# A change to a kernel

A Trainium2 kernel in raw Bass for eight cores. Each change is traced through the code before it is run; then its result is given, and at the end why.

## The inputs

From the reference program:

~~~python
kernel_name = 'mk_recurrent_d1_jaxref_r8_6a5a20'
~~~

The reference program's inputs, by name, type and shape, before any split over the cores:

~~~text
L0_attn_hidden_states: float32 [4, 1024, 256]
L0_attn_Wq: float32 [256, 2048]
L0_attn_bq: float32 [2048]
L0_attn_Wcmp: float32 [256, 1]
L0_attn_bcmp: float32 [1]
L0_attn_Wk: float32 [256, 128]
L0_attn_bk: float32 [128]
L0_attn_Wv: float32 [256, 128]
L0_attn_bv: float32 [128]
L0_attn_Wlk: float32 [256, 2048]
L0_attn_blk: float32 [2048]
L0_attn_Wlv: float32 [256, 2048]
L0_attn_blv: float32 [2048]
L0_attn_qn_w: float32 [128]
L0_attn_kn_w: float32 [128]
L0_attn_Wo: float32 [2048, 256]
L0_attn_bo: float32 [256]
L0_ffn_W1: float32 [1024, 256]
L0_ffn_W2: float32 [256, 1024]
L0_ffn_W3: float32 [1024, 256]
~~~

## The kernel

This version passes the check below. Parts that the changes do not touch are left out, as marked.

~~~python
from contextlib import ExitStack
import concourse.bass as bass
from concourse import mybir
F32, F16, BF16 = mybir.dt.float32, mybir.dt.float16, mybir.dt.bfloat16
ALU, ACT, AX = mybir.AluOpType, mybir.ActivationFunctionType, mybir.AxisListType
B, S, HID, NH, D, FF = 4, 1024, 256, 16, 128, 1024
CORES = 8
PARTS = CORES // B
P = 128
RATIO, TOPK = 4, 8
HALF = D // 4
ROT = 2 * HALF
KC = HID // P
NT = S // P
OWN = S // PARTS
QT = OWN // P
KVR = OWN + P
KT = KVR // P
C = S // RATIO
CT = P // RATIO
# ... lines 21 to 27 left out
FC = FF // P
W = 512
TILES = NH * QT
HG = W // D
# ... lines 32 to 35 left out
RMS_EPS, LN_EPS, DEN_MIN = 1e-6, 1e-5, 1e-9
NEG = -1e30
PICKED = 1e30
FWHT_SCALE = float(FF) ** -0.5
EXP = ACT.Exp
# ... lines 41 to 49 left out
CS, CS_COLS = layout((("ident", P), ("keep", P), ("next", P), ("group", CT), ("had", P), ("natural", C // P * C)))
BF, BF_COLS = layout((("ident", P), ("mask_l", 2 * 2 * P), ("mask_s", MS[QT])))
ET = C // P
# ... lines 53 to 70 left out
PROJ, TURN, VAL, HAD, FFU, DOWN, WOUT = range(7)
HALVES = 2
HW = OWN // HALVES
HT = HW // P
FILL = 5
STEPS = {HAD: (38, 39, 40, 41), DOWN: (50, 54, 57, 60),
# ... lines 77 to 83 left out
def timetable():
    jobs = {m: [] for m in range(START, LAST)}
    for n, (_, _, _, ready) in enumerate(CHAIN):
        for kind, m in ((TURN, ready), (PROJ, ready - AHEAD["project"])):
# ... lines 88 to 94 left out
    for kind, steps in STEPS.items():
        for n, m in enumerate(steps):
            jobs[m].append((kind, n))
    jobs[START] = [(PROJ, 0), (PROJ, 1), (FFU, 0), (FFU, 1), (FFU, 2), (TURN, 0), (TURN, 1), (PROJ, 2), (FFU, 3),
                   (FFU, 4), (TURN, 2), (PROJ, 3), (PROJ, 4), (PROJ, 5)]
    return jobs
JOBS = timetable()
ORDER = [j for m in sorted(JOBS) for j in JOBS[m]]
PLACE = {j: n for n, j in enumerate(ORDER)}
def up_of(n):
    side, r = divmod(n, HALVES * FC // 2)
    return r // (FC // 2), side * (FC // 2) + r % (FC // 2)
def units_at(task, m):
    return [n for n, c in enumerate(CHAIN) if c[3] - AHEAD[task] == m]
def program(nc, x, xown, wqkv, qkb, wo, w1t, w3t, w2t, small, consts, spread, tables, masks, out):
    ctx = ExitStack()
    with ctx:
        def sb(name, shape, dt):
            return ctx.enter_context(nc.sbuf_tensor(name, shape, dt))
        def bank(name):
# ... lines 115 to 121 stand in the diff
        uph, upl = sb("uph", [P, 2, KC, FF // 2], F16), sb("upl", [P, 2, KC, FF // 2], F16)
        xio = stg[0][:, 0:QT * HID].rearrange("p (t h) -> p t h", t=QT)
        f_z = stg[0][:, QT * HID:2 * QT * HID].rearrange("p (t h) -> p t h", t=QT)
        gate = stg[1][:, 0:QT * HID].rearrange("p (t h) -> p t h", t=QT)
        sums = sb("sums", [P, QT, HID], F32)
# ... lines 127 to 135 left out
        xnh, xnl = sb("xnh", [P, KC, KVR], F16), sb("xnl", [P, KC, KVR], F16)
        xqh, xql = sb("xqh", [P, KC, OWN], F16), sb("xql", [P, KC, OWN], F16)
        xqf = sb("xqf", [P, KC, OWN], F32)
        wst = sb("wst", [P, 3, KC, W], F32)
        wch, wcl = sb("wch", [P, 2, 3, KC, W], F16), sb("wcl", [P, 2, 3, KC, W], F16)
        qkb_in = sb("qkb_in", [P, 2, W], F32)
        bvh = sb("bvh", [P, NH], F32)
        qh, ql = sb("qh", [P, 2, HG, P], F16), sb("ql", [P, 2, HG, P], F16)
        kh, kl = sb("kh", [P, HG, KVR], F16), sb("kl", [P, HG, KVR], F16)
        vf = sb("vf", [P, KT, HG, D], F32)
        YB, SB, FB = 5, 2, 4
        y = sb("y", [P, YB, HG, D], F32)
        sq = sb("sq", [P, SB, HG, D], F32)
        ss = sb("ss", [P, FB, HG], F32)
        rk = sb("rk", [P, FB, HG], F32)
        rot1, rot2 = sb("rot1", [P, HG, ROT], F32), sb("rot2", [P, HG, 2, HALF], F32)
# ... lines 152 to 161 stand in the diff
        early, _ = layout((("x", NT * HID), ("dot", 2 * HID), ("bd", NT * CT), ("ent", KC * C), ("lw", RATIO * NT),
                           ("lg", NT), ("gm", NT), ("gs", NT), ("gr", NT), ("spread", RATIO * P)))
# ... lines 164 to 170 stand in the diff
        xrow = scrap("x").rearrange("p (t h) -> p t h", t=NT)
        angles = scrap("tables").rearrange("p (t a d) -> p t a d", t=TAB, a=3)
        c_dot, c_lg = scrap("dot").rearrange("p (b h) -> p b h", b=2), scrap("lg")
# ... lines 174 to 178 left out
        by_tile = "p (e d) -> p e d"
        c_y, c_sq, c_t1, c_t2 = (scrap(n).rearrange(by_tile, e=ET) for n in ("y", "sq", "t1", "t2"))
        c_s, c_r = scrap("s"), scrap("r")
        ckh, ckl = sb("ckh", [P, C], F16), sb("ckl", [P, C], F16)
# ... lines 183 to 195 stand in the diff
        def par(name, rows=slice(0, P)):
            a, b = SM[name]
            return sml[rows, a:b]
        def cst(name, rows=slice(0, P)):
            a, b = CS[name]
            return cs[rows, a:b]
        ident, keep, following = cst("ident"), cst("keep"), cst("next")
        natural = cst("natural").rearrange("p (e c) -> p e c", e=ET)
# ... lines 204 to 209 left out
        SC = [bank("score0"), bank("score1"), bank("score2")]
        T = bank("turn")
        X = bank("context")
        LG, WT = slice(0, RATIO * NT), slice(RATIO * NT, RATIO * NT + NT)
        late_in = sem("late_in")
        consts_in, small_in, tables_in, spread_in, masks_in = (
            sem("consts_in"), sem("small_in"), sem("tables_in"), sem("spread_in"), sem("masks_in"))
        x_in = [sem("x_in0"), sem("x_in1")]
        w_in = [sem("wq_in"), sem("wk_in"), sem("wv_in")]
        b_in = [sem("bq_in"), sem("bk_in")]
# ... lines 220 to 227 stand in the diff
        ln_stats, ln_aggr, ln_log, ln_rstd, xn_rows = (
            sem("ln_stats"), sem("ln_aggr"), sem("ln_log"), sem("ln_rstd"), sem("xn_rows"))
        xt_done, xth_done, xtl_done = sem("xt_done"), sem("xth_done"), sem("xtl_done")
        xqt_done, xqh_done, xqf_done, xql_done = sem("xqt_done"), sem("xqh_done"), sem("xqf_done"), sem("xql_done")
        lg_done, lt_done, c_step, lw_sub, lw_exp, lw_done, wt_done, bd_done, ent_done, ent_copied = (
            sem("lg_done"), sem("lt_done"), sem("c_step"), sem("lw_sub"), sem("lw_exp"), sem("lw_done"),
            sem("wt_done"), sem("bd_done"), sem("ent_done"), sem("ent_copied"))
        cv_rows, cv_turned, cv_done = sem("cv_rows"), sem("cv_turned"), sem("cv_done")
        ckv_done, ck_sq, ck_log, ck_rstd, ck_step, ck_turned, ckh_done, comp_done = (
            sem("ckv_done"), sem("ck_sq"), sem("ck_log"), sem("ck_rstd"), sem("ck_step"), sem("ck_turned"),
            sem("ckh_done"), sem("comp_done"))
        w_hi = [sem("wq_hi"), sem("wk_hi"), sem("wv_hi")]
        w_lo = [sem("wq_lo"), sem("wk_lo"), sem("wv_lo")]
        proj_done, biased, squared, summed = sem("proj_done"), sem("biased"), sem("squared"), sem("summed")
        fac_log, fac_done, q_negated = sem("fac_log"), sem("fac_done"), sem("q_negated")
        rot_parts, rotated, k_scaled = sem("rot_parts"), sem("rotated"), sem("k_scaled")
        hi_done, lo_done, v_done = sem("hi_done"), sem("lo_done"), sem("v_done")
        scores_done, top8_done, locmax_done, max_done, exp_done = (
            sem("scores_done"), sem("top8_done"), sem("locmax_done"), sem("max_done"),
            sem("exp_done"))
        sum_sel, den_done, sel_done, p_ready, turned, pt_ready, pv_done, ctx_done = (
            sem("sum_sel"), sem("den_done"), sem("sel_done"), sem("p_ready"), sem("turned"), sem("pt_ready"),
            sem("pv_done"), sem("ctx_done"))
        th_done, gate_done, hid_done = sem("th_done"), sem("gate_done"), sem("hid_done")
# ... lines 252 to 254 left out
        def bank_of(kind, n):
            return J[PLACE[kind, n] % len(J)]
# ... lines 257 to 267 left out
        QUERY_BANK = (SC[2], X)
# ... lines 269 to 336 left out
        def _(pool):
# ... lines 338 to 341 left out
            def rotate(n):
# ... lines 343 to 347 left out
                of = y[:, n % YB, :, :]
# ... lines 349 to 360 left out
            def k_scale(n):
                pool.wait_ge(fac_done, n + 1)
                pool.wait_ge(rotated, n + 1)
                to = y[:, n % YB, :, :]
                pool.tensor_tensor(to, to, per_head(rk[:, n % FB, :]), ALU.mult).then_inc(k_scaled, 1)
            def scale(m):
                q, g, t, h = split_tile(m)
                if q and SEEN[t] < CHUNKS[t] * P:
                    pool.wait_ge(turned, m - HG + 1)
                    pool.memset(prob[:, h, SEEN[t]:CHUNKS[t] * P], 0.0)
                pool.wait_ge(sel_done, m + 1)
                by_itself(pool)
                pool.tensor_scalar(prob[:, h, C:W], prob[:, h, C:W], rden[:, h, 1:2], 1.0,
                                   ALU.mult, ALU.mult).then_inc(p_ready, 1)
            def up_low(s):
                n, k = divmod(s, KC)
                pool.wait_ge(up_hi, s + 1)
                pool.tensor_tensor(upl[:, n, k, :], (w1f, w3f)[n][:, k, FF // 2:FF], uph[:, n, k, :],
                                   ALU.subtract).then_inc(up_lo, 1)
            def output_low(g):
                pool.wait_ge(wo_hi, g + 1)
                heads = slice(g * HG, g * HG + HG)
                pool.tensor_tensor(wo_halves[g][:, 1, :, :], wof[:, heads, :], wo_halves[g][:, 0, :, :],
                                   ALU.subtract).then_inc(wo_lo, 1)
            def context_low(q):
                pool.wait_ge(ctx_hi, q + 1)
                if q >= 2:
# ... lines 388 to 393 stand in the diff
                pool.wait_ge(s_done, (NG - 2) * QT + t + 1)
                pool.tensor_tensor(sums[:, t, :], sums[:, t, :], gate[:, t, :], ALU.mult).then_inc(z_done, 1)
                pool.wait_ge(z_done, t + 1)
                pool.tensor_tensor(xio[:, t, :], xio[:, t, :], sums[:, t, :], ALU.add).then_inc(base_done, 1)
            def hadamard_stage(n, minus):
                src, dst = stg[n % 2], stg[1 - n % 2]
                r = (1 << n) * HID
# ... lines 401 to 406 left out
                if minus:
                    pool.tensor_tensor(o[:, :, 1, :], a[:, :, 0, :], a[:, :, 1, :], ALU.subtract).then_inc(had_step, 1)
                else:
                    pool.tensor_tensor(o[:, :, 0, :], a[:, :, 0, :], a[:, :, 1, :], ALU.add).then_inc(had_step, 1)
            def rope_tables(first, of, count, w, ws, done):
                at = slice(first, first + count)
# ... lines 413 to 416 left out
                cos = angles[:, of:of + count, 0:1, :].broadcast_to(four)
                pool.tensor_tensor(tabc[:, at, 0:ROT].rearrange("p t (a d) -> p t a d", a=2), cos, by_row(w),
                                   ALU.mult).then_inc(done, 1)
                pool.tensor_tensor(tabs[:, at, :].rearrange("p t (a d) -> p t a d", a=2), angles[:, of:of + count, 1:3, :],
                                   by_row(ws), ALU.mult).then_inc(done, 1)
            pool.memset(eps_c[:, 0:1], LN_EPS)
            pool.memset(eps_c[:, 1:2], RMS_EPS)
            pool.memset(eps_c[:, 2:3], RMS_EPS * D).then_inc(set_done, 1)
# ... lines 425 to 430 stand in the diff
            pool.wait_ge(small_in, 16)
            rope_tables(TAB_K, 0, KT + ET, "kw", "kws", tabk_ready)
            rotate(0)
            rotate(1)
            k_scale(0)
            k_scale(1)
# ... lines 437 to 448 stand in the diff
                for n in units_at("scale", m):
                    if CHAIN[n][0] == KEY:
                        k_scale(n)
                for n in units_at("rotate", m):
                    rotate(n)
                for (a, k), at in SPLIT_HI.items():
# ... lines 455 to 460 stand in the diff
                    output_low(WO_STEPS.index(m))
                if m in CONTEXT_STEPS:
                    context_low(CONTEXT_STEPS[m])
                if m in BUTTERFLY_STEPS:
                    hadamard_stage(*divmod(BUTTERFLY_STEPS.index(m), 2))
                if m in BASE_STEPS:
                    base(BASE_STEPS.index(m))
        @block.scalar
        def _(act):
            def weights_high(g, a, k):
                act.wait_ge(w_in[a], 16 * (g + 1))
                if g >= 2:
                    last = PLACE[VAL, (g - 1) * KT - 1] if a == 2 else PLACE[PROJ, UNIT[(QRY, KEY)[a], g - 2, (QT - 1, KT - 1)[a]]]
                    act.wait_ge(proj_done, last + 1)
                act.activation(wch[:, g % 2, a, k, :], wst[:, a, k, :], ACT.Copy).then_inc(w_hi[a], 1)
# ... lines 476 to 481 left out
            def v_rows(n):
                act.wait_ge(proj_done, PLACE[VAL, n] + 1)
                g, j = divmod(n, KT)
# ... lines 485 to 491 stand in the diff
                if kind == QRY:
                    at = (g * QT + t) % QB
                    first, to = nrq[:, at, :], rq[:, at, :]
                    act.activation(first, ss[:, n % FB, :], ACT.Ln, bias=eps_c[:, 2:3]).then_inc(fac_log, 1)
                else:
                    first = to = rk[:, n % FB, :]
                    act.activation(first, ss[:, n % FB, :], ACT.Ln, bias=eps_c[:, 1:2], scale=1.0 / D).then_inc(fac_log, 1)
                act.wait_ge(fac_log, n + 1)
                act.activation(to, first, EXP, scale=-0.5).then_inc(fac_done, 1)
            def q_negate(n):
                _, g, t, _ = CHAIN[n]
                at = (g * QT + t) % QB
                act.wait_ge(fac_done, n + 1)
                act.activation(nrq[:, at, :], rq[:, at, :], ACT.Copy, scale=-1.0).then_inc(q_negated, 1)
            def high(n):
                kind, g, j, _ = CHAIN[n]
                act.wait_ge(proj_done, PLACE[TURN, n] + 1)
                if kind == QRY:
# ... lines 510 to 512 left out
                    to = qh[:, q % 2, :, :]
                else:
                    if g:
                        act.wait_ge(scores_done, keys_before(g, j))
                    to = kh[:, :, j * P:j * P + P]
                of = bank_of(TURN, n)[:, :].rearrange("p (h d) -> p h d", h=HG)
                if kind == QRY:
                    act.activation(to, of, ACT.Copy, scale=plain_w[:, 0:1]).then_inc(hi_done, 1)
                else:
                    act.activation(to, of, ACT.Copy).then_inc(hi_done, 1)
            def exps(m):
                (q, g, t, h), i = split_tile(m), m % 2
                ns = sparse_cols(t)
# ... lines 526 to 533 stand in the diff
                act.wait_ge(sel_done, m + 1)
                act.activation(prob[:, h, 0:ns], prob[:, h, 0:ns], ACT.Copy,
                               scale=rden[:, h, 0:1]).then_inc(psc_ready, 1)
            def up_high(s):
                n, k = divmod(s, KC)
                act.wait_ge(stage_in[n], 16)
# ... lines 540 to 545 stand in the diff
            def context_high(q):
                act.wait_ge(ctx_done, q + 1)
                if q >= 2:
                    act.wait_ge(proj_done, PLACE[WOUT, q - 2] + 1)
                act.activation(ctx_h[:, q % 2, :, :], ctx_f[:, :, :], ACT.Copy).then_inc(ctx_hi, 1)
# ... lines 551 to 558 stand in the diff
                act.wait_ge(logistic_step, steps[0] + 1)
                act.activation(to, to, ACT.Ln, bias=ones_f[:, 0:1]).then_inc(logistic_step, 1)
                act.wait_ge(logistic_step, steps[0] + 2)
                act.activation(to, to, EXP, scale=-1.0).then_inc(done, 1)
                steps[0] += 2
            def hidden_gate(n):
                place = PLACE[FFU, n]
                act.wait_ge(proj_done, place + 1)
                if n >= 2:
                    act.wait_ge(gate_done, n - 1)
                logistic(f_th[:, n % 2, :], bank_of(FFU, n)[:, 0:HW], 1.0, th_done)
            def output_gate(t):
                place = PLACE[DOWN, t]
                act.wait_ge(proj_done, place + 1)
                if t:
                    act.wait_ge(y_done, t)
                logistic(f_g[:, :], bank_of(DOWN, t)[:, 0:HID], FWHT_SCALE, fth_done)
# ... lines 576 to 588 left out
            def rows_high(n):
                of, k, cols = key_rows_bank(n)
# ... lines 591 to 598 left out
            def block_exp():
                act.wait_ge(lw_sub, 1)
                act.activation(c_lw[:, :, :], c_lw[:, :, :], EXP).then_inc(lw_exp, 1)
            def copy_entries():
                act.wait_ge(ent_done, 2)
                act.activation(c_ent[:, :, :].rearrange("p k c -> p (k c)"), SC[2][:, :],
                               ACT.Copy).then_inc(ent_copied, 1)
# ... lines 606 to 608 left out
            def compressed_norms():
                act.wait_ge(ck_step, 2)
                act.activation(c_r[:, :], c_s[:, :], ACT.Ln, bias=eps_c[:, 1:2], scale=1.0 / D).then_inc(ck_log, 1)
                act.wait_ge(ck_log, 1)
                act.activation(c_r[:, :], c_r[:, :], EXP, scale=-0.5).then_inc(ck_rstd, 1)
            def compressed_high():
                act.wait_ge(ck_turned, 1)
                act.activation(ckh[:, :], T[:, 0:C], ACT.Copy).then_inc(ckh_done, 1)
# ... lines 617 to 623 stand in the diff
            act.wait_ge(set_done, 2)
            act.preload_act_table_set(LOG_EXP)
            norm_factors(0)
# ... lines 627 to 641 left out
            factors(1)
            hidden_gate(1)
            hidden_gate(2)
# ... lines 645 to 653 stand in the diff
            compressed_norms()
            factors(2)
            q_negate(2)
# ... lines 657 to 660 left out
            act.wait_ge(plain_done, 1)
            high(2)
            squares(3)
# ... lines 664 to 669 stand in the diff
                    scale(m - LAG_SCALE)
                if 0 <= m - LAG_EXP < TILES:
                    exps(m - LAG_EXP)
                if m in CONTEXT_STEPS:
# ... lines 674 to 679 stand in the diff
                    for g in range(NG):
                        if g and m == g * QT * HG + at:
                            weights_high(g, a, k)
                for kind, n in JOBS[m]:
                    if kind == VAL:
                        v_rows(n)
                    elif kind == TURN:
                        high(n)
                    elif kind in (HAD, FFU, DOWN):
                        {HAD: hadamard_rows, FFU: hidden_gate, DOWN: output_gate}[kind](n)
# ... lines 690 to 699 left out
        def _(dve):
# ... lines 701 to 712 left out
            def low(n):
# ... lines 714 to 720 left out
                of = bank_of(TURN, n)[:, :].rearrange("p (h d) -> p h d", h=HG)
# ... lines 722 to 736 left out
            def context(q):
# ... lines 738 to 744 left out
                dve.tensor_tensor(ctx_f[:, :, :], X[:, :].rearrange("p (h s) -> p h s", h=HG),
                                  per_head(bvh[:, g * HG:g * HG + HG]), ALU.add).then_inc(ctx_done, 1)
            def top8(m):
                (q, g, t, h), i = split_tile(m), m % 2
                ns = sparse_cols(t)
# ... lines 750 to 755 stand in the diff
                                         1.0, -3.0e38, ALU.add, ALU.max, st[:, i, 8:9]).then_inc(locmax_done, 1)
            def mark(m):
# ... lines 758 to 760 left out
                by_itself(dve)
                dve.match_replace(marked[:, i, 0:ns], st[:, i, 0:TOPK], SC[m % 3][:, 0:ns], PICKED)
# ... lines 763 to 783 stand in the diff
                    dve.bn_stats(lns[:, t, :], xrow[:, t, :]).then_inc(ln_stats, 1)
                dve.wait_ge(ln_stats, sum(len(g) for g in GROUPS[:n + 1]))
# ... lines 786 to 788 left out
            def normalise_rows(n):
                dve.wait_ge(ln_rstd, n + 1)
                for t in GROUPS[n]:
                    dve.tensor_scalar(xrow[:, t, :], xrow[:, t, :], lnm[:, t, 0:1], lnr[:, t:t + 1], ALU.subtract,
                                      ALU.mult).then_inc(xn_rows, 1)
            def rows_low(n):
                of, k, cols = key_rows_bank(n)
                dve.wait_ge(xth_done, n + 1)
                dve.tensor_tensor(xnl[:, k, cols], of, xnh[:, k, cols], ALU.subtract).then_inc(xtl_done, 1)
            def queries_low(k):
                dve.wait_ge(xqf_done, k + 1)
                dve.tensor_tensor(xql[:, k, :], QUERY_BANK[k][:, :], xqh[:, k, :], ALU.subtract).then_inc(xql_done, 1)
# ... lines 801 to 835 left out
            def compressed_rows():
                dve.wait_ge(ckv_done, 1)
                dve.wait_ge(late_in, 32)
                rows = SC[0][:, :].rearrange("p (e d) -> p e d", e=ET)
# ... lines 840 to 842 left out
            def rotate_entries():
# ... lines 844 to 846 left out
                dve.tensor_tensor(c_t1[:, :, :], c_y[:, :, 0:ROT], tabc[:, TAB_E:TAB_E + ET, :],
                                  ALU.mult).then_inc(ck_step, 1)
                pairs = "p e (a d) -> p e a d"
                halves = c_y[:, :, 0:ROT].rearrange(pairs, a=2)
                dve.tensor_tensor(c_t2[:, :, :].rearrange(pairs, a=2), halves[:, :, ::-1, :],
                                  tabs[:, TAB_E:TAB_E + ET, :].rearrange(pairs, a=2), ALU.mult).then_inc(ck_step, 1)
# ... lines 853 to 856 left out
                dve.tensor_tensor(c_y[:, :, :], c_y[:, :, :], per_head(c_r[:, :], ET), ALU.mult).then_inc(ck_step, 1)
            def compressed_low():
                dve.wait_ge(ckh_done, 1)
                dve.tensor_tensor(ckl[:, :], T[:, 0:C], ckh[:, :], ALU.subtract).then_inc(comp_done, 1)
            def hidden(n):
                bank_ = bank_of(FFU, n)
                dve.wait_ge(th_done, n + 1)
                if n:
                    dve.wait_ge(hid_done, n)
# ... lines 866 to 872 stand in the diff
                                         ALU.mult).then_inc(y_done, 1)
            def attention_sum(n):
                g, t = divmod(n, QT)
                dve.wait_ge(proj_done, PLACE[WOUT, n] + 1)
                if g:
                    dve.wait_ge(s_done, n - QT + 1)
                before = sums[:, t, :] if g else par("bo")
                dve.tensor_tensor(sums[:, t, :], bank_of(WOUT, n)[:, 0:HID], before, ALU.add).then_inc(s_done, 1)
            def last_share(t):
                n = (NG - 1) * QT + t
                dve.wait_ge(proj_done, PLACE[WOUT, n] + 1)
                dve.wait_ge(y_done, t + 1)
                dve.tensor_tensor(f_z[:, t, :], bank_of(WOUT, n)[:, 0:HID], gate[:, t, :], ALU.mult).then_inc(s_done, 1)
# ... lines 886 to 923 left out
            for m in range(LAST):
# ... lines 925 to 940 left out
                for kind, n in JOBS[m]:
                    if kind == PROJ:
# ... lines 943 to 950 stand in the diff
                        if n < (NG - 1) * QT:
                            attention_sum(n)
# ... lines 953 to 962 left out
        def _(pe):
            def split_product(out_, lhs, rhs, start, stop):
                pairs = ((lhs[0], rhs[0]), (lhs[0], rhs[1]), (lhs[1], rhs[0]))
                for n, (l, r) in enumerate(pairs):
                    ins = pe.matmul(out_, l, r, start=start and n == 0, stop=stop and n == 2)
                return ins
            def project(n):
                kind, g, j, _ = CHAIN[n]
                bank_ = turn_of(PROJ, n)
# ... lines 972 to 978 left out
                rows = slice(j * P, j * P + P)
                for k in range(KC):
                    ins = split_product(bank_[:, :], (xh[:, k, rows], xl[:, k, rows]),
                                        (wch[:, g % 2, a, k, :], wcl[:, g % 2, a, k, :]), k == 0, k == KC - 1)
                ins.then_inc(proj_done, 1)
            def project_values(n):
                g, j = divmod(n, KT)
                bank_ = turn_of(VAL, n)
                pe.wait_ge(w_lo[2], KC * (g + 1))
                rows = slice(j * P, j * P + P)
                for k in range(KC):
                    ins = split_product(bank_[:, :], (xnh[:, k, rows], xnl[:, k, rows]),
                                        (wch[:, g % 2, 2, k, :], wcl[:, g % 2, 2, k, :]), k == 0, k == KC - 1)
                ins.then_inc(proj_done, 1)
            def turn_heads(n):
                kind, g, j, _ = CHAIN[n]
                bank_ = turn_of(TURN, n)
# ... lines 996 to 999 left out
                for h in range(HG):
                    ins = pe.matmul(bank_[:, h * P:h * P + P], y[:, n % YB, h, :], ident, start=(h == 0),
                                    stop=(h == HG - 1), is_transpose=True)
                ins.then_inc(proj_done, 1)
            def scores(m):
# ... lines 1005 to 1011 left out
                to = SC[m % 3]
# ... lines 1013 to 1016 left out
            def turn(m):
# ... lines 1018 to 1020 left out
                to = turned_bank(m)
# ... lines 1022 to 1024 left out
                for n, b in enumerate(blocks):
                    ins = pe.matmul(to[:, n * P:n * P + P], prob[:, h, b * P:b * P + P], ident, start=(n == 0),
                                    stop=(n == len(blocks) - 1), is_transpose=True)
                ins.then_inc(turned, 1)
            def values(m):
# ... lines 1030 to 1037 left out
                to = context_of(q, h)
                jobs = [cvf[:, n, :] for n in range(CHUNKS[t])] + [vf[:, t, h, :], vf[:, t + 1, h, :]]
                for n, v in enumerate(jobs):
                    cols = slice(n * P, n * P + P)
                    ins = pe.matmul(to[:, h * P:h * P + P], v, pt[:, i, cols], start=(n == 0),
                                    stop=(n == len(jobs) - 1))
                ins.then_inc(pv_done, 1)
            def key_rows():
                pe.wait_ge(xn_rows, len(GROUPS[0]))
                for k in range(KC):
                    for r in range(W // P):
                        ins = pe.transpose(SC[k][:, r * P:r * P + P], xrow[:, KS0 + r, k * P:k * P + P], ident)
                    ins.then_inc(xt_done, 1)
                for k in range(KC):
                    ins = pe.transpose(T[:, k * P:k * P + P], xrow[:, NT - 1, k * P:k * P + P], ident)
                ins.then_inc(xt_done, 1)
            def query_rows():
                for k in range(KC):
                    for p in range(QT):
                        to = QUERY_BANK[k][:, p * P:p * P + P]
                        pe.matmul(to, xrow[:, KS0 + p, k * P:k * P + P], keep, start=True, stop=False)
                        ins = pe.matmul(to, xrow[:, KS0 + p + 1, k * P:k * P + P], following, start=False, stop=True)
                    ins.then_inc(xqt_done, 1)
            def turn_logits():
# ... lines 1062 to 1064 left out
                for r in range(RATIO):
                    ins = pe.matmul(X[0:CT, r * NT:r * NT + NT], cs[:, CS["ident"][0] + r:CS["ident"][1]:RATIO],
                                    c_lg[:, :], start=True, stop=True)
                ins.then_inc(lt_done, 1)
            def weights_by_row():
                pe.wait_ge(spread_in, 16)
                pe.wait_ge(lw_done, 1)
                for r in range(RATIO):
                    ins = pe.matmul(X[:, WT], c_spread[:, r * P:r * P + P], c_lw[:, r, :], start=(r == 0),
                                    stop=(r == RATIO - 1))
                ins.then_inc(wt_done, 1)
            def entries(tiles):
                pe.wait_ge(bd_done, 1)
                for t in tiles:
                    for k in range(KC):
                        a = k * C + t * CT
                        ins = pe.matmul(SC[2][:, a:a + CT], xrow[:, t, k * P:k * P + P], c_bd[:, t, :], start=True,
                                        stop=True)
                ins.then_inc(ent_done, 1)
            def compressed_rows():
                pe.wait_ge(ent_copied, 1)
                pe.wait_ge(late_in, 32)
                for e in range(ET):
                    for k in range(KC):
                        ins = pe.matmul(SC[0][:, e * 2 * D:(e + 1) * 2 * D], c_ent[:, k, e * P:e * P + P], wkv[:, k, :],
                                        start=(k == 0), stop=(k == KC - 1))
                ins.then_inc(ckv_done, 1)
            def turn_compressed():
                pe.wait_ge(ck_step, 6)
                for e in range(ET):
                    ins = pe.matmul(T[:, 0:C], c_y[:, e, :], natural[:, e, :], start=(e == 0), stop=(e == ET - 1))
                ins.then_inc(ck_turned, 1)
            def order_values():
                pe.wait_ge(cv_rows, 1)
                for to in range(ET):
                    for e in range(ET):
                        ins = pe.matmul(X[:, to * P:to * P + P], natural[:, e, to * P:to * P + P], c_cv[:, e, :],
# ... lines 1102 to 1111 left out
            def hadamard(n):
                bank_ = turn_of(HAD, n)
# ... lines 1114 to 1116 left out
            def up(n):
                half, j = up_of(n)
                bank_ = turn_of(FFU, n)
# ... lines 1120 to 1123 left out
                hcol = slice(j * P, j * P + P)
                rows = slice(half * HW, half * HW + HW)
                if j >= FC // 2:
                    hcol = slice((j - FC // 2) * P, (j - FC // 2) * P + P)
                    pe.wait_ge(up_lo, 2 * KC)
                    for i in range(2):
                        for k in range(KC):
                            ins = split_product(bank_[:, i * HW:i * HW + HW], (uph[:, i, k, hcol], upl[:, i, k, hcol]),
                                                (xqh[:, k, rows], xql[:, k, rows]), k == 0, k == KC - 1)
                    ins.then_inc(proj_done, 1)
                    return
                for i, w in enumerate((w1f, w3f)):
                    for k in range(KC):
                        ins = pe.matmul(bank_[:, i * HW:i * HW + HW], w[:, k, hcol], xqf[:, k, rows], start=(k == 0),
                                        stop=(k == KC - 1))
                ins.then_inc(proj_done, 1)
# ... lines 1140 to 1149 stand in the diff
                if q < QUADS - 1:
                    pe.wait_ge(ctx_lo, q + 1)
                if q == QUADS - 1:
                    pe.wait_ge(ctx_done, q + 1)
                    heads_out(q, bank_, 0, HG - 1)
                    pe.wait_ge(ctx_done, q + 2)
                    heads_out(q, bank_, HG - 1, HG).then_inc(proj_done, 1)
# ... lines 1157 to 1159 left out
                heads_out(q, bank_, 0, HG).then_inc(proj_done, 1)
            def heads_out(q, bank_, first, last):
                for h in range(first, last):
                    if q == QUADS - 1:
                        ins = pe.matmul(bank_[:, 0:HID], ctx_f[:, h, :], wof[:, q // QT * HG + h, :], start=(h == 0),
# ... lines 1165 to 1167 left out
                    ins = split_product(bank_[:, 0:HID], (ctx_h[:, q % 2, h, :], ctx_l[:, q % 2, h, :]),
# ... lines 1169 to 1263 left out
def kernel(**inputs):
# ... lines 1265 to 1269 left out
    rows = lambda w: np.ascontiguousarray(w.reshape(-1, P, w.shape[1]).transpose(1, 0, 2).reshape(P, -1))
# ... lines 1271 to 1288 left out
    hidden = a("hidden_states")
    maps = []
    for core in range(CORES):
        b, part = divmod(core, PARTS)
        consts, spread, tables, masks = shape_constants(part)
        by_tile = hidden[b].reshape(NT, P, HID)
# ... lines 1295 to 1303 left out
    for core in range(CORES):
# ... lines 1305 to 1307 left out
~~~

## The check

Each version is built for the chip and then run in the instruction-level simulator with its race detector on. The run must end, and the outputs must be finite and agree with the reference within bounds. A version can fail by a data race, a semaphore race, a deadlock, NaN or inf, wrong values, a read of memory that it has not written, or a refusal by the build. The simulator fills memory that was never written with NaN and refuses most reads of bytes that still belong to an earlier tile. The race detector takes semaphore waits and drains, with what follows from them, as order. Queue order serves between TensorE's matmuls and transposes, except in the row-tile case below; on another engine it does not order a compute instruction's write after an earlier compute instruction's read, whatever the distance. It also counts as data races, when nothing orders them, two engines on one PSUM bank and 32-partition quadrant, reads included; two matmuls from different row tiles of one tiling mode into one bank and quadrant; and two Pool instructions in which different Q7 cores both read or both write the same 16 partitions, the cores being counted from each operand's start partition. A wait on an engine's compute instruction covers its earlier compute instructions. Most reads of SBUF or PSUM bytes last written under another tensor's name are refused, padding included.

## Change 1, to the kernel above

~~~diff
--- before.py
+++ after.py
@@ -115,7 +115,9 @@
             return ctx.enter_context(nc.psum_tensor(name, [P, W], F32))
         def sem(name):
             return ctx.enter_context(nc.semaphore(name))
-        w2f = sb("w2f", [P, FC, HID], F32)
+        w2s = sb("w2s", [P, FC * HID], F32)
+        w2h, w2l = (w2s[:, n * FC * HID // 2:(n + 1) * FC * HID // 2].bitcast(F16).rearrange("p (f d) -> p f d", f=FC)
+                    for n in range(2))
         wof = sb("wof", [P, NH, HID], F32)
         stg = [sb("stage0", [P, KC * FF], F32), sb("stage1", [P, KC * FF], F32)]
         w1f, w3f = (stg[n][:, :].rearrange("p (k f) -> p k f", k=KC) for n in range(2))
@@ -152,10 +154,10 @@
         QB = 3
         rq, nrq = sb("rq", [P, QB, HG], F32), sb("nrq", [P, QB, HG], F32)
         ctx_f = sb("ctx_f", [P, HG, P], F32)
-        wo_first = sb("wo_first", [P, HG * HID], F32)
+        wo_first = xqf[:, :, :].rearrange("p k s -> p (k s)")
         ctx_h, ctx_l = (sml[:, n * W:n * W + W].bitcast(F16).rearrange("p (b h s) -> p b h s", b=2, h=HG) for n in range(2))
         def output_halves(g):
-            of = wof[:, (g - 1) * HG:g * HG, :].rearrange("p h d -> p (h d)") if g else wo_first[:, :]
+            of = wof[:, (g - 1) * HG:g * HG, :].rearrange("p h d -> p (h d)") if g else wo_first
             return of.bitcast(F16).rearrange("p (n h d) -> p n h d", n=2, h=HG)
         wo_halves = [output_halves(g) for g in range(NG)]
         lns, lnm, lnr = sb("lns", [P, NT, 6], F32), sb("lnm", [P, NT, 2], F32), sb("lnr", [P, NT], F32)
@@ -164,7 +166,7 @@
         early_wof = wof[:, :, :].rearrange("p h d -> p (h d)")
         also, _ = layout((("tables", (KT + ET + QT) * 3 * HALF), ("y", C), ("sq", C), ("t1", ET * ROT), ("t2", ET * ROT), ("r", ET),
                           ("s", ET)))
-        early_w2f = w2f[:, :, :].rearrange("p f d -> p (f d)")
+        early_w2f = w2s[:, :]
         def scrap(name, rows=P):
             where, parts = (early_wof, early) if name in early else (early_w2f, also)
             return where[0:rows, parts[name][0]:parts[name][1]]
@@ -183,13 +185,16 @@
         cvf = sb("cvf", [P, C // P, D], F32)
         sloc = sb("sloc", [P, 2, 2 * P], F32)
         marked = sb("marked", [P, 2, C], F32)
-        st = sb("st", [P, 2, 10], F32)
-        nm = sb("nm", [P, 2, 2], F32)
-        den, rden = sb("den", [P, 2, 2], F32), sb("rden", [P, 4, 2], F32)
+        st = sb("st", [P, 2, 16], F32)
+        nm = sb("nm", [P, 2, 9], F32)
+        den, rden = sb("den", [P, 2, 2, 2], F32), sb("rden", [P, 4, 2], F32)
+        larger = sb("larger", [P, 2, 2], F32)
         prob = sb("prob", [P, 4, W], F32)
         pt = sb("pt", [P, 2, W], F32)
-        hid = sb("hid", [P, HALVES * FC, HW], F32)
-        c_cv = hid[:, HALVES * FC - 1, :].rearrange(by_tile, e=ET)
+        hidh, hidl = sb("hidh", [P, HALVES * FC, HW], F16), sb("hidl", [P, HALVES * FC, HW], F16)
+        HB = 3
+        c_cv = sums[:, 0, :].rearrange(by_tile, e=ET)
+        hidf = sb("hidf", [P, HB, HW], F32)
         f_th = sb("f_th", [P, 2, HW], F32)
         f_g = sb("f_g", [P, HID], F32)
         f_a = f_g
@@ -220,8 +225,10 @@
         w2_in, wo_in, xr_in, o_out = sem("w2_in"), sem("wo_in"), sem("xr_in"), sem("o_out")
         stage_in = [sem("stage_in%d" % i) for i in range(2)]
         set_done, tabk_ready, tabq_ready = sem("set_done"), sem("tabk_ready"), sem("tabq_ready")
+        small_set = sem("small_set")
         had_step, had_done = sem("had_step"), sem("had_done")
         up_hi, up_lo = sem("up_hi"), sem("up_lo")
+        hid_hi, hid_lo, w2_hi = sem("hid_hi"), sem("hid_lo"), sem("w2_hi")
         plain_one, plain_done = sem("plain_one"), sem("plain_done")
         bv_done = sem("bv_done")
         wo_hi, wo_lo, ctx_hi, ctx_lo = sem("wo_hi"), sem("wo_lo"), sem("ctx_hi"), sem("ctx_lo")
@@ -388,6 +395,11 @@
                     pool.wait_ge(proj_done, PLACE[WOUT, q - 2] + 1)
                 pool.tensor_tensor(ctx_l[:, q % 2, :, :], ctx_f[:, :, :], ctx_h[:, q % 2, :, :],
                                    ALU.subtract).then_inc(ctx_lo, 1)
+            def hidden_low(n):
+                half, j = up_of(n)
+                pool.wait_ge(hid_hi, n + 1)
+                pool.tensor_tensor(hidl[:, half * FC + j, :], hidf[:, n % HB, :], hidh[:, half * FC + j, :],
+                                   ALU.subtract).then_inc(hid_lo, 1)
             def base(t):
                 pool.wait_ge(y_done, t + 1)
                 pool.wait_ge(xr_in, 16)
@@ -425,6 +437,8 @@
             pool.memset(ones_f[:, :], 1.0).then_inc(set_done, 1)
             pool.memset(plain_w[0:ROT, :], 1.0).then_inc(plain_one, 1)
             pool.memset(prob[:, :, :], 0.0).then_inc(set_done, 1)
+            pool.memset(st[:, :, :], 0.0).then_inc(small_set, 1)
+            pool.memset(den[:, :, :, :], DEN_MIN).then_inc(small_set, 1)
             for k in range(KC):
                 weights_low(0, 1, k)
             pool.wait_ge(tables_in, 16)
@@ -437,12 +451,16 @@
             for k in range(KC):
                 weights_low(0, 0, k)
             rope_tables(TAB_Q, TAB_Q, QT, "qw", "qws", tabq_ready)
+            for n in range(3):
+                hidden_low(n)
             rotate(2)
+            hidden_low(3)
             rotate(3)
             k_scale(3)
             rotate(4)
             for k in range(KC):
                 weights_low(0, 2, k)
+            hidden_low(4)
             for m in range(LAST):
                 if 0 <= m - LAG_SCALE < TILES:
                     scale(m - LAG_SCALE)
@@ -455,6 +473,8 @@
                     for g in range(NG):
                         if g and m == g * QT * HG + at + 1:
                             weights_low(g, a, k)
+                if m and m - 1 in STEPS[FFU]:
+                    hidden_low(STEPS[FFU].index(m - 1))
                 if m in UP_STEPS:
                     up_low(UP_STEPS.index(m))
                 if m in WO_STEPS:
@@ -485,7 +505,7 @@
                 if g:
                     act.wait_ge(pv_done, keys_before(g, j))
                 act.activation(vf[:, j, :, :].rearrange("p h d -> p (h d)"), bank_of(VAL, n)[:, :],
-                               ACT.Copy).then_inc(v_done, 1)
+                               ACT.Copy, scale=0.5).then_inc(v_done, 1)
             def factors(n):
                 kind, g, t, _ = CHAIN[n]
                 act.wait_ge(summed, n + 1)
@@ -526,8 +546,8 @@
                 act.wait_ge(max_done, m + 1)
                 act.activation(SC[m % 3][:, 0:ns], SC[m % 3][:, 0:ns], EXP, bias=nm[:, i, 0:1],
                                scale=rq[:, q % QB, h:h + 1])
-                act.activation(prob[:, h, C:W], sloc[:, i, :], EXP, bias=nm[:, i, 1:2],
-                               scale=rq[:, q % QB, h:h + 1], accum_out=den[:, i, 1:2]).then_inc(exp_done, 1)
+                act.activation(prob[:, h, C:W], sloc[:, i, :], EXP, bias=nm[:, i, 4:5],
+                               scale=rq[:, q % QB, h:h + 1], accum_out=den[:, i, 1, 0:1]).then_inc(exp_done, 1)
             def scale(m):
                 q, g, t, h = split_tile(m)
                 ns = sparse_cols(t)
@@ -540,6 +560,8 @@
                 act.activation(uph[:, n, k, :], (w1f, w3f)[n][:, k, FF // 2:FF], ACT.Copy).then_inc(up_hi, 1)
             def output_high(g):
                 act.wait_ge(wo_in, 16)
+                if g == 0:
+                    act.wait_ge(proj_done, PLACE[FFU, HALVES * FC // 2 - 1] + 1)
                 if g:
                     act.wait_ge(wo_lo, g)
                 act.activation(wo_halves[g][:, 0, :, :], wof[:, g * HG:g * HG + HG, :], ACT.Copy).then_inc(wo_hi, 1)
@@ -551,8 +573,12 @@
             def hadamard_rows(n):
                 place = PLACE[HAD, n]
                 act.wait_ge(proj_done, place + 1)
-                act.activation(w2f[:, 2 * n:2 * n + 2, :].rearrange("p a b -> p (a b)"), bank_of(HAD, n)[:, :],
-                               ACT.Copy).then_inc(had_done, 1)
+                act.activation(w2h[:, 2 * n:2 * n + 2, :].rearrange("p a b -> p (a b)"), bank_of(HAD, n)[:, :],
+                               ACT.Copy).then_inc(w2_hi, 1)
+            def hidden_high(n):
+                half, j = up_of(n)
+                act.wait_ge(hid_done, n + 1)
+                act.activation(hidh[:, half * FC + j, :], hidf[:, n % HB, :], ACT.Copy).then_inc(hid_hi, 1)
             steps = [0]
             def logistic(to, of, scale, done):
                 act.activation(to, of, EXP, scale=-scale).then_inc(logistic_step, 1)
@@ -617,7 +643,7 @@
             def compressed_values():
                 act.wait_ge(cv_turned, 1)
                 act.activation(cvf[:, :, :], X[:, 0:C].rearrange("p (e d) -> p e d", e=ET),
-                               ACT.Copy).then_inc(cv_done, 1)
+                               ACT.Copy, scale=0.5).then_inc(cv_done, 1)
             def plain_weights():
                 rows = slice(ROT, D)
                 act.activation(plain_w[rows, :], par("qwt", rows), ACT.Copy, scale=par("kwt", rows)).then_inc(plain_done, 1)
@@ -645,9 +671,12 @@
             act.wait_ge(late_in, 32)
             act.activation(bvh[:, :], par("bvt"), ACT.Copy, scale=0.5).then_inc(bv_done, 1)
             plain_weights()
+            hidden_high(0)
+            hidden_high(1)
             copy_entries()
             high(0)
             high(1)
+            hidden_high(2)
             squares(2)
             compressed_squares()
             hidden_gate(3)
@@ -664,6 +693,8 @@
             for k in range(KC):
                 weights_high(0, 2, k)
             factors(3)
+            hidden_high(3)
+            hidden_high(4)
             squares(4)
             for m in range(LAST):
                 if 0 <= m - LAG_SCALE < TILES:
@@ -674,6 +705,8 @@
                     context_high(CONTEXT_STEPS[m])
                 for n in units_at("factor", m):
                     factors(n)
+                if m and m - 1 in STEPS[FFU]:
+                    hidden_high(STEPS[FFU].index(m - 1))
                 if m in UP_STEPS:
                     up_high(UP_STEPS.index(m))
                 for (a, k), at in SPLIT_HI.items():
@@ -750,6 +783,8 @@
                 dve.wait_ge(scores_done, m + 1)
                 if h == 0:
                     dve.wait_ge(q_negated, q + 1)
+                if m == 0:
+                    dve.wait_ge(small_set, 2)
                 by_itself(dve)
                 dve.max(st[:, i, 0:TOPK], SC[m % 3][:, 0:ns]).then_inc(top8_done, 1)
                 dve.tensor_tensor_reduce(sloc[:, i, :], SC[m % 3][:, C:W], mask_l[:, int(t == 2), :],
@@ -763,21 +798,23 @@
             def shift(m):
                 (q, _, _, h), i = split_tile(m), m % 2
                 dve.wait_ge(locmax_done, m + 1)
-                dve.tensor_scalar(nm[:, i, :], st[:, i, 0:9:8], 0.1 * NEG, nrq[:, q % QB, h:h + 1], ALU.max,
+                two_threes = st[:, i, :].rearrange("p (a b) -> p a b", a=2)[:, :, 0:3]
+                three_twos = nm[:, i, :].rearrange("p (a b) -> p a b", a=3)[:, :, 0:2]
+                dve.tensor_scalar(three_twos, two_threes, 0.1 * NEG, nrq[:, q % QB, h:h + 1], ALU.max,
                                   ALU.mult).then_inc(max_done, 1)
             def select(m):
                 (_, _, t, h), i = split_tile(m), m % 2
                 ns = sparse_cols(t)
                 dve.wait_ge(exp_done, m + 1)
                 dve.scalar_tensor_tensor(prob[:, h, 0:ns], marked[:, i, 0:ns], 0.5 * PICKED, SC[m % 3][:, 0:ns],
-                                         ALU.is_ge, ALU.mult, accum_out=den[:, i, 0:1]).then_inc(sum_sel, 1)
+                                         ALU.is_ge, ALU.mult, accum_out=den[:, i, 0, 0:1]).then_inc(sum_sel, 1)
             def guard(m):
                 i = m % 2
                 dve.wait_ge(sum_sel, m + 1)
-                dve.tensor_scalar(den[:, i, :], den[:, i, :], DEN_MIN, 2.0, ALU.max, ALU.mult).then_inc(den_done, 1)
+                dve.tensor_reduce(larger[:, i, :], den[:, i, :, :], AX.X, ALU.max).then_inc(den_done, 1)
             def factors(m):
                 dve.wait_ge(den_done, m + 1)
-                dve.reciprocal(rden[:, m % HG, :], den[:, m % 2, :]).then_inc(sel_done, 1)
+                dve.reciprocal(rden[:, m % HG, :], larger[:, m % 2, :]).then_inc(sel_done, 1)
             def row_statistics(n):
                 dve.wait_ge(x_in[n], 16)
                 for t in GROUPS[n]:
@@ -866,7 +903,14 @@
                 dve.tensor_tensor(f_a[:, :], f_th[:, n % 2, :], bank_[:, 0:HW], ALU.mult).then_inc(gate_done, 1)
                 dve.wait_ge(gate_done, n + 1)
                 half, j = up_of(n)
-                dve.tensor_tensor(hid[:, half * FC + j, :], f_a[:, :], bank_[:, HW:2 * HW], ALU.mult).then_inc(hid_done, 1)
+                if n >= HB:
+                    dve.wait_ge(hid_lo, n - HB + 1)
+                dve.tensor_tensor(hidf[:, n % HB, :], f_a[:, :], bank_[:, HW:2 * HW], ALU.mult).then_inc(hid_done, 1)
+            def hadamard_low(n):
+                dve.wait_ge(w2_hi, n + 1)
+                rows = slice(2 * n, 2 * n + 2)
+                dve.tensor_tensor(w2l[:, rows, :].rearrange("p a b -> p (a b)"), bank_of(HAD, n)[:, :],
+                                  w2h[:, rows, :].rearrange("p a b -> p (a b)"), ALU.subtract).then_inc(had_done, 1)
             def gating(t):
                 dve.wait_ge(fth_done, t + 1)
                 dve.scalar_tensor_tensor(gate[:, t, :], bank_of(DOWN, t)[:, 0:HID], FWHT_SCALE, f_g[:, :], ALU.mult,
@@ -943,8 +987,8 @@
                         add_bias(n)
                     elif kind == TURN:
                         low(n)
-                    elif kind in (FFU, DOWN):
-                        {FFU: hidden, DOWN: gating}[kind](n)
+                    elif kind in (HAD, FFU, DOWN):
+                        {HAD: hadamard_low, FFU: hidden, DOWN: gating}[kind](n)
                     elif kind == WOUT:
                         if n == QUADS - 1:
                             last_context(HG - 1, HG)
@@ -1140,10 +1184,12 @@
             def down(t):
                 bank_ = turn_of(DOWN, t)
                 rows = slice(t % HT * P, t % HT * P + P)
-                pe.wait_ge(hid_done, HALVES * FC)
+                pe.wait_ge(hid_lo, HALVES * FC)
                 pe.wait_ge(had_done, KC * FF // W)
                 for j in range(FC):
-                    ins = pe.matmul(bank_[:, 0:HID], hid[:, t // HT * FC + j, rows], w2f[:, j, :], start=(j == 0), stop=(j == FC - 1))
+                    to = t // HT * FC + j
+                    ins = split_product(bank_[:, 0:HID], (hidh[:, to, rows], hidl[:, to, rows]), (w2h[:, j, :], w2l[:, j, :]),
+                                        j == 0, j == FC - 1)
                 ins.then_inc(proj_done, 1)
             def attention_out(q):
                 bank_ = turn_of(WOUT, q)
~~~

### Trace

**Step 1, hunks in order.**
- `w2f` becomes `w2s` [P, 2048] F32 with two F16 views `w2h`, `w2l`.
- `wo_first` becomes a view of `xqf`; `early_w2f` is `w2s[:, :]`.
- `st` is 16 wide, `nm` 9, `den` [P,2,2,2], `larger` new. `hid` becomes `hidh`, `hidl` F16 and a ring `hidf` of 3. `c_cv` moves to `sums[:, 0, :]`.
- New semaphores: `small_set`, `hid_hi`, `hid_lo`, `w2_hi`.
- Pool gains `hidden_low` (startup, and at m with m-1 in `STEPS[FFU]`) and two memsets.
- ScalarE: `v_rows` and `compressed_values` scale by 0.5; `exps` uses `nm[4:5]` and `den[:, i, 1, 0:1]`; `output_high(0)` gets a wait; `hadamard_rows` writes `w2h`; `hidden_high` is added.
- VectorE: a `small_set` wait in the top-8 step, a new `shift`, `select` and `guard` destinations, `hidden` with a ring wait, `hadamard_low`.
- TensorE: `down` waits on `hid_lo` and uses `split_product`.

**Step 2, sizes of the views.** FC = 8, HID = 256. Each half of `w2s` is 1024 fp32 columns = 2048 F16 = 8 × 256. `hadamard_rows(n)` writes rows 2n and 2n+1 (512 values from a 512-column bank); n = 0..3 covers all 8. `wo_first` needs 4·256 = 1024 columns and `xqf` has 2·512 = 1024. `c_cv` needs 2·128 = 256, one row of `sums`. Space per partition: -4096 for `wo_first`, 16384 to 8192+8192 for the hidden rows, +3072 for `hidf`, and +136 for the small tiles. The total shrinks.

**Step 3, w2s over the scraps.** Does anything still read the tables, `y`, `sq` when w2h/w2l are written? The tables take 11·96 = 1056 columns, so w2l from column 1024 meets the last 32, read by Pool in `rope_tables(TAB_Q...)`. HAD steps are 38 to 41. Pool has passed that call before its later rotations, whose results reach TensorE and, through proj_done, VectorE; waits cover earlier instructions. `c_y` is read by TensorE long before the HAD matmul, and proj_done covers that for ScalarE, then w2_hi for VectorE. The name `w2s` is one tensor, so ownership holds too.

**Step 4, the HAD bank.** ScalarE reads it, increments `w2_hi`; `hadamard_low(n)` waits `n + 1`, so the two readers never share the bank at once. `had_done` now comes from the later reader, so any release keyed on it is the right one; the body of `turn_of` is left out. `down` waits `had_done` 4 = 1024·2/512, and w2h is covered through VectorE's wait on w2_hi.

**Step 5, the hidf ring.** `hidden(0..2)` take slots 0..2 without a wait. `hidden(3)` waits hid_lo ≥ 1, so slot 0 was read by `hidden_low(0)`, which itself waited `hid_hi` 1, so ScalarE's read is done too. n = 8: slot 2, waits 6, i.e. `hidden_low(5)`, slot 2. n = 15: slot 0, waits 13, `hidden_low(12)`, slot 0. Counts match. `up_of` maps n = 0..15 to 16 distinct rows. TensorE's wait hid_lo ≥ 16 covers both halves.

**Step 6, are all 16 calls made?** Startup has Pool calls 0,1,2,3,4 and ScalarE calls 0,1,2,3,4. In the loop the call number is `STEPS[FFU].index(m - 1)`. The tuple is left out. Since `enumerate(steps)` numbers jobs from 0 and `jobs[START]` is overwritten with FFU 0..4, the first FILL = 5 entries look like START, and `if m` skips m - 1 = -1. Loop numbers are then 5..15. The exact tuple cannot be checked.

**Step 7, startup cycle?** Pool: low(0..2), rotate(2), low(3), rotate(3). ScalarE: high halves 0, 1, `high(0)`, `high(1)`, half 2, squares(2), ..., `high(2)`, squares(3), factors(3), halves 3, 4. Pool low(2) needs ScalarE past `high(1)`, which needs TURN 1, which needs rotate(1) and k_scale(1), both earlier on Pool. Low(3) comes after factors(3), which needs `high(2)`, TURN 2, rotate(2): Pool has issued that already. Factors(3) needs unit 3's squares, not rotate(3). `hidden(4)` waits hid_lo 2, which Pool gives before rotate(2). No cycle in the printed lines; VectorE's startup order (886 to 923) is left out.

**Step 8, in the loop.** At m ScalarE converts the unit whose hidden step VectorE did at m-1; Pool follows. A ring stall needs the unit three earlier, at least two steps back. `hadamard_low` waits on the same step's ScalarE job, as `hidden` waits on `hidden_gate`. Open.

**Step 9, wo_first over xqf.** Who reads `xqf`? `up` for j < 4, which is n < 8 since `divmod(n, 8)` gives side 0. `output_high(0)` waits `PLACE[FFU, 7] + 1`, and later units read xqh and xql. Pool's low half follows `wo_hi`. Does this wait stall forever? That needs FFU 7 to be scheduled far behind WO_STEPS[0]; both tuples are left out, so nothing printed shows it.

**Step 10, c_cv in sums.** TensorE reads it in `order_values`. The first `sums[:, 0, :]` write shown is `attention_sum(0)`, after proj_done of WOUT 0, a later TensorE instruction. That wait orders it.

**Step 11, shift.** Input columns 0,1,2,8,9,10; output columns 0,1,3,4,6,7. In stream order st[0] goes to nm[0] and st[8] to nm[4], exactly what `exps` reads. Columns 9 and 10 hold zero from the Pool memset, behind `small_set` ≥ 2 (two increments, waited at m = 0 for both slots). Six elements on each side, but shapes 2×3 against 3×2; the Trainium skill's write-accounting page says the count written must match the destination exactly, and it does. Whether the builder compares shapes is not printed. The outer sizes, 2 and 3, also fail the two-port condition in the Trainium skill's VectorE page.

**Step 12, denominators.** den[.., 1] stays DEN_MIN, the memset being ordered before ScalarE's accumulate through small_set, then max_done. `guard` takes the maximum over X: [P,2,2] to [P,2], equal to max(den, DEN_MIN). The factor 2 is gone, and both `vf` and `cvf` carry 0.5, so p/den · v/2 equals the old value; `bvh` already had 0.5. `guard(m+2)` writes `larger` after waiting sum_sel m+3, an increment issued behind `factors(m)`. `select(m+2)` overwrites den behind the den_done wait made in `factors(m)`. ScalarE's accumulate had to come after a later reader before; now the last den reader is `guard`, earlier.

**Step 13, precision and operands.** `split_product` keeps hi·hi, hi·lo, lo·hi with start only on j = 0's first and stop on j = 7's last. F16 pairs keep about 22 bits for values of moderate size. Every new Pool operand is in SBUF at partition 0. The VectorE subtraction has one PSUM input.

**Step 14, weighing.** No fault was found in the printed lines. The riskiest new access is ScalarE's F16 write over `xqf`, closed by `act.wait_ge(proj_done, PLACE[FFU, HALVES * FC // 2 - 1] + 1)`. The remaining risk is a schedule cycle in unprinted step tuples or a refusal of the 2×3 to 3×2 operand pair. The forecast is a pass.

Verdict before the run: it passes the check (chance of passing: 78 in 100).

### Result

The version passed the check. It also gave the right result on a Trainium2 chip.

## Why change 1 passed

A near version failed with a data race:

~~~text
RaceCondition: Single-core race (core 0)
WRITE(hidf) without proper synchronization with prior op READ(hidf) which is Pool instruction #50, but this WRITE is only synchronized with Pool instructions through #45.
Prior Instruction I-208 :  PL TensorTensor wait:S[hid_hi]>=1 out=[dt.float16@hidl_set:[[4096, 128], [1, 256]]] in=[dt.float32@hidf_set:[[768, 128], [1, 256]], dt.float16@hidh_set:[[4096, 128], [1, 256]]] op=AluOpType.subtract  update:S[hid_lo]++1
[cut]
~~~

From that version to this one:

~~~diff
--- before.py
+++ after.py
@@ -474,5 +474,5 @@
                         if g and m == g * QT * HG + at + 1:
                             weights_low(g, a, k)
-                if m - 1 in STEPS[FFU]:
+                if m and m - 1 in STEPS[FFU]:
                     hidden_low(STEPS[FFU].index(m - 1))
                 if m in UP_STEPS:
@@ -706,5 +706,5 @@
                 for n in units_at("factor", m):
                     factors(n)
-                if m - 1 in STEPS[FFU]:
+                if m and m - 1 in STEPS[FFU]:
                     hidden_high(STEPS[FFU].index(m - 1))
                 if m in UP_STEPS:
~~~

The easiest place to break is the hand-over of the three `hidf` slots. Each unit must be converted exactly once, because `hidden(n)` trusts `dve.wait_ge(hid_lo, n - HB + 1)` and `down` trusts `pe.wait_ge(hid_lo, HALVES * FC)`. Units 0 to 4 are converted before the loop. `if m and m - 1 in STEPS[FFU]` keeps trip 0 from converting one again.

The near version lacks `m and`. The tuple is left out, but the message fits -1 as its first entry. At m = 0, `index(-1)` is 0, so `hidden_high(0)` and `hidden_low(0)` run a second time. I-208, Pool #50, waits `S[hid_hi]>=1`, exactly `hidden_low(0)`, and reads slot 0. The writer is likely `hidden(6)`: it waits for `hid_lo` 4, which does not cover a repeat issued after `hidden_low(4)`.

The sixth increment of `hid_lo` would then be the repeat. `hidden(8)`'s wait for 6 could pass before `hidden_low(5)` has read slot 2. The repeated `hidden_high(0)` would also put whatever slot 0 then holds into unit 0's row.

The deciding rule is from the code: a count waited for as `n - HB + 1` orders a slot's reuse only if each unit adds one, in order. The message shows the lost order.

The trace in hindsight. The forecast was right. Step 6 decided it by reading `if m` as the skip of m - 1 = -1, and step 5 by matching ring counts: `hidden(8)` waits 6, `hidden(15)` waits 13. Step 6 rested on the left-out `STEPS[FFU]`, steps 7 and 8 on VectorE's unseen order, step 9 on `WO_STEPS`, and step 12 on the unseen VectorE order that puts an increment behind `factors(m)`. The result settles the startup and loop cycles, the early wait in `output_high(0)`, and whether the builder accepts the 2×3 to 3×2 operands of `shift`.

To carry over. When start-up calls and a loop's step table both issue the same counted conversion, enumerate the unit numbers each side issues, trip 0 included, and check that every unit adds exactly one count before trusting a ring wait.
